# A change to a kernel

A Trainium2 kernel in raw Bass. Each change is traced through the code before it is run; then its result is given, and at the end why.

## The inputs

The reference program's inputs, by name, type and shape:

~~~text
L0_attn_x: float32 [4, 512, 256]
L0_attn_W_q: float32 [256, 256]
L0_attn_W_kv: float32 [256, 256]
L0_attn_W_o: float32 [256, 256]
L0_ffn_router_w: float32 [8, 256]
L0_ffn_w1: float32 [8, 256, 64]
L0_ffn_w2: float32 [8, 64, 256]
L0_ffn_w3: float32 [8, 256, 64]
L1_attn_Wq: float32 [256, 256]
L1_attn_bq: float32 [256]
L1_attn_Wk: float32 [256, 256]
L1_attn_bk: float32 [256]
L1_attn_Wv: float32 [256, 256]
L1_attn_bv: float32 [256]
L1_attn_Wg: float32 [256, 256]
L1_attn_bg: float32 [256]
L1_ffn_gate_w: float32 [256, 8]
L1_ffn_w1: float32 [8, 256, 1024]
L1_ffn_b1: float32 [8, 1024]
L1_ffn_w2: float32 [8, 1024, 256]
L1_ffn_b2: float32 [8, 256]
L1_ffn_wd: float32 [8, 256, 32]
L1_ffn_wu: float32 [8, 32, 256]
L1_ffn_sw1: float32 [256, 1024]
L1_ffn_sb1: float32 [1024]
L1_ffn_sw2: float32 [1024, 256]
L1_ffn_sb2: float32 [256]
L1_ffn_swd: float32 [256, 32]
L1_ffn_swu: float32 [32, 256]
~~~

## The kernel

This version passes the check below. Parts that the changes do not touch are left out, as marked.

~~~python
from contextlib import ExitStack
import numpy as np
import concourse.bass as bass
from concourse import mybir
ALU = mybir.AluOpType
ACT = mybir.ActivationFunctionType
AX = mybir.AxisListType
F32, F16, BF16, U32 = mybir.dt.float32, mybir.dt.float16, mybir.dt.bfloat16, mybir.dt.uint32
P = 128
NSEQ, SEQ, D = 4, 512, 256
# ... lines 11 to 16 stand in the diff
FF0 = 64
C0 = E * FF0 // P
HID = 1024
HC = HID // P
RANK = 32
CAP = int(T * 1.25 / E)
SLOTS = 2 * CAP
ST = SLOTS // P
WS = 64.0
LORA = 3 * RANK
LROWS = LORA + 2
UNITS = HC + 1
EPS = 1e-5
EARLY = 2
U0, M0 = EARLY * UNITS, EARLY * TPS
# ... lines 32 to 43 left out
    def next(self):
        self.done += 1
        return self.trip * self.per + (self.base + self.done)
def build(nc, a, out):
    ctx = ExitStack()
    with ctx:
        def sb(name, shape, dt):
            return ctx.enter_context(nc.sbuf_tensor(name, shape, dt))
        x = sb("x", [P, NT, D], F32)
        s = sb("s", [P, NT, D], F32)
        xTh = sb("xTh", [P, KC, T], F16)
        xTl = sb("xTl", [P, KC, T], F16)
        big = [sb(f"big{k}", [P, NT * D], F32) for k in range(3)]
        toks = [r[:, :].rearrange("p (t d) -> p t d", t=NT) for r in big]
        xn = toks[0]
        aq = toks[0]
        kvn = toks[1]
        ffn = toks[2]
        w1p = [big[1 - q][:, 0:2048].bitcast(F16).rearrange("p (h k f) -> p h k f", h=2, k=KC) for q in range(2)]
        w2p = [big[1 - q][:, 2048:4096].bitcast(F16).rearrange("p (h c d) -> p h c d", h=2, c=HC) for q in range(2)]
        ybuf = sb("ybuf", [P, 2560], F32)
        xTb = ybuf[:, 0:2048].bitcast(BF16).rearrange("p (k t) -> p k t", k=KC)
# ... lines 66 to 69 left out
        wp0 = hlf[:, 0:2048].rearrange("p (h k f) -> p h k f", h=2, k=KC)
# ... lines 71 to 73 left out
        g3T = hh[:, C0:HC, :].rearrange("p c n -> p (c n)")[0:3 * E, 0:T].bitcast(BF16)
        early = sb("early", [P, 5120], F32)
        natural = early[:, 0:2048].rearrange("p (k f) -> p k f", k=KC)
        wqkv = early[:, 2048:3072].rearrange("p (k f) -> p k f", k=KC)
        woT = early[:, 3072:3584].rearrange("p (k f) -> p k f", k=KC)
        dft = early[:, 3584:4096].rearrange("p (k f) -> p k f", k=KC)
        idft = early[:, 4096:4608].rearrange("p (k f) -> p k f", k=KC)
# ... lines 81 to 96 left out
        work = sb("work", [P, 2560], F32)
        cw = work[:, 0:512].rearrange("p (k d) -> p k d", k=KC)
# ... lines 99 to 107 left out
        wuf = big[2][0:LROWS, 0:2304].rearrange("p (e d) -> p e d", e=E + 1)
        wut = big[2][0:LROWS, 2304:3456].bitcast(F16).rearrange("p (e d) -> p e d", e=E + 1)
        wdf = big[2][:, 3456:4032].rearrange("p (k e r) -> p k e r", k=KC, e=E + 1)
# ... lines 111 to 113 left out
        wus = sb("wus", [LROWS, E + 1, D], F16)
        wdh = sb("wdh", [P, E + 1, KC, LORA], F16)
        wdl = sb("wdl", [P, E + 1, KC, LORA], F16)
# ... lines 117 to 121 left out
        ident = sb("ident", [P, P], F32)
# ... lines 123 to 133 left out
        mv = sb("mv", [P, NT, 2], F32)
        var = sb("var", [P, NT], F32)
        sd = sb("sd", [P, NT], F32)
        rstd = sb("rstd", [P, NT], F32)
        lg = sb("lg", [P, NT, E], F32)
        mx = sb("mx", [P, 2, NT], F32)
        rk = sb("rk", [P, 2, NT], F32)
        gt = sb("gt", [P, 4, NT], F32)
        oh = sb("oh", [P, NT, 2, E], F32)
        sflat = s[:, :, :].rearrange("p t d -> p (t d)")
        lg2 = sflat[:, 0:128].rearrange("p (t e) -> p t e", t=NT)
        cand = sflat[:, 128:256].rearrange("p (t e) -> p t e", t=NT)
        gate = sflat[:, 256:384].rearrange("p (t e) -> p t e", t=NT)
        gateb = sflat[:, 384:512].rearrange("p (t e) -> p t e", t=NT)
        g3f = sflat[:, 512:896].rearrange("p (t c e) -> p t c e", t=NT, c=3)
        g3 = sflat[:, 896:1088].bitcast(BF16).rearrange("p (t c e) -> p t c e", t=NT, c=3)
        pos = ybuf[:, 0:256].rearrange("p (t k e) -> p t k e", t=NT, k=2)
        tot = ybuf[:, 256:512].rearrange("p (t c) -> p t c", t=NT)
        base = ybuf[:, 512:768].rearrange("p (t c) -> p t c", t=NT)
        te = ybuf[:, 768:896].bitcast(F16).rearrange("p (t k e) -> p t k e", t=NT, k=2)
        pk = ybuf[:, 896:928].rearrange("p (t k) -> p t k", t=NT)
        keep = ybuf[:, 928:960].rearrange("p (t k) -> p t k", t=NT)
        slotf = ybuf[:, 960:992].rearrange("p (t k) -> p t k", t=NT)
        eb8 = ybuf[:, 1024:1280].rearrange("p (t k e) -> p t k e", t=NT, k=2)
# ... lines 158 to 160 left out
        idx = sb("idx", [P, ST, E], U32)
        idxc = [sb(f"idxc{q}", [P, ST], U32) for q in range(2)]
        pfx = [sb(f"pfx{q}", [P, D], F32) for q in range(2)]
        bank = [ctx.enter_context(nc.psum_tensor(f"bank{k}", [P, 512], F32)) for k in range(8)]
        xs_dram = nc.dram_tensor("xs_rows", (T, 2 * D), F16, kind="Internal").ap()
        y_dram = nc.dram_tensor("y_rows", (E * SLOTS, D), F32, kind="Internal").ap()
# ... lines 167 to 173 stand in the diff
        s_router_in = sem("router_in")
        s_pk_ready = sem("pk_ready")
# ... lines 176 to 179 left out
        s_prep = sem("prep")
# ... lines 181 to 186 left out
        s_fold_ready = sem("fold_ready")
        s_fold_hi = sem("fold_hi")
        s_fold_lo = sem("fold_lo")
        s_cw_set = sem("cw_set")
        s_stats_ready = sem("stats_ready")
        s_var_ready = sem("var_ready")
        s_sd_ready = sem("sd_ready")
        s_xn_ready = sem("xn_ready")
# ... lines 195 to 200 stand in the diff
        s_gT_ready = sem("gT_ready")
        s_gT_set = sem("gT_set")
# ... lines 203 to 209 left out
        s_s0_ready = sem("s0_ready")
# ... lines 211 to 215 left out
        s_silu0 = sem("silu0")
# ... lines 217 to 237 left out
        s_dve_link = sem("dve_link")
        s_pool_link = sem("pool_link")
# ... lines 240 to 246 left out
        s_s_set = sem("s_set")
        s_x1_used = sem("x1_used")
        s_x3_rounded = sem("x3_rounded")
        s_y0_set = sem("y0_set")
# ... lines 251 to 254 left out
        s_hf_split = sem("hf_split")
        s_hi_ready = sem("hi_ready")
        s_xT_lo = sem("xT_lo")
        s_spectra = sem("spectra")
        s_zT_copied = sem("zT_copied")
# ... lines 260 to 262 left out
        free = {
            "cum_ready": 1,
            "y0_ready": 1,
            "y_ready": 1,
            "z_made": 2,
            "s_set": 2,
# ... lines 269 to 290 left out
        def _(sp):
# ... lines 292 to 295 left out
            sp.sem_inc(s_s_set, free["s_set"])
            sp.sem_inc(s_x1_used, free["x1_used"])
            sp.sem_inc(s_x3_rounded, free["x3_rounded"])
            sp.sem_inc(s_y0_set, free["y0_set"])
# ... lines 300 to 303 left out
            sp.sem_inc(s_hf_split, free["hf_split"])
            sp.sem_inc(s_hi_ready, free["hi_ready"])
            sp.sem_inc(s_xT_lo, free["xT_lo"])
            sp.sem_inc(s_spectra, free["spectra"])
            sp.sem_inc(s_zT_copied, free["zT_copied"])
            sp.sem_inc(s_hg_ready, free["hg_ready"])
# ... lines 310 to 318 stand in the diff
            sp.dma_start(woT, kp(a["w_oT"])).then_inc(s_qkv_in, 16)
            sp.dma_start(idft, kp(a["idft"])).then_inc(s_qkv_in, 16)
# ... lines 321 to 363 left out
        def _(pool):
# ... lines 365 to 387 left out
            g.tensor_copy(ffn0, natural).then_inc(s_prep, 1)
            g.tensor_scalar(wuf, wuf, WS, None, ALU.mult).then_inc(s_pool_link, 1)
            pool.wait_ge(s_pool_link, link.next())
            g.tensor_copy(wut, wuf).then_inc(s_pool_link, 1)
# ... lines 392 to 410 stand in the diff
                def tile(k):
                    return kvn[:, bass.ds(t + k, 1), :].rearrange("p o d -> p (o d)")
                pool.wait_ge(made, t + 2 + (free["spectra"], 0)[layer])
                apart(pool)
                pool.wait_ge(s_cum_ready, t + layer * NT + free["cum_ready"])
# ... lines 416 to 422 left out
            with pool.Fori(0, NSEQ) as b:
                link.enter(b, TPS)
                prefix(b, 0)
                for j in range(TPS):
                    pool.wait_ge(s_z_made, b * TPS + (j + 1) + free["z_made"])
                    apart(pool)
                    g.tensor_tensor(zb[:, j, NH:P], zb[:, j, NH:P], zb[:, j, P + NH:D], ALU.subtract).then_inc(s_pool_link, 1)
                    pool.wait_ge(s_pool_link, link.next())
# ... lines 431 to 436 stand in the diff
            g.tensor_copy(wa1[:, 0, :, :].rearrange("p k f -> p (k f)"), stA[:, :]).then_inc(s_pool_link, 1)
            pool.wait_ge(s_pool_link, link.next())
            g.tensor_tensor(wa1[:, 1, :, :].rearrange("p k f -> p (k f)"), stA[:, :],
                            wa1[:, 0, :, :].rearrange("p k f -> p (k f)"), ALU.subtract).then_inc(s_wa_split, 1)
            with pool.Fori(0, NSEQ) as b:
                seq = bass.ts(b, TPS)
# ... lines 443 to 503 left out
        def _(pe):
            mm = nc.tensor.matmul
            def split_mm(dst, lh, ll, rh, rl, start, stop):
                mm(dst, lh, rh, start=start, stop=False)
                mm(dst, lh, rl, start=False, stop=False)
# ... lines 509 to 528 stand in the diff
                        last = nc.tensor.transpose(bank[t % TPS][:, k * P:(k + 1) * P], xn[:, t, k * P:(k + 1) * P],
                                                   ident[:, :])
                    last.then_inc(s_xT_ready, 1)
            def router(layer, k0):
                for t in range(NT):
                    for k in range(KC):
                        last = split_mm(bank[k0][:, t * E:(t + 1) * E], tok(t, k, xTh), tok(t, k, xTl),
                                        rwh[:, layer, k, :], rwl[:, layer, k, :], k == 0, k == KC - 1)
                last.then_inc(s_logits_ready, 1)
            def cumulate(b, j, layer):
# ... lines 539 to 544 left out
                ins = mm(dst, tri[:, :], tile(t), start=True, stop=(j == 0))
                if j == 1:
                    ins = mm(dst, ones[:, :], tile(t - 1), start=False, stop=True)
                elif j > 1:
                    pe.wait_ge(s_pfx_ready, b * 2 + (layer * 2 * NSEQ + j - 1))
                    ins = mm(dst, ones[:, :], pfx[j - 2][:, :], start=False, stop=True)
# ... lines 551 to 557 stand in the diff
            pe.wait_ge(s_fold_lo, 2)
            pe.wait_ge(s_cw_set, 1)
            with pe.Fori(0, NSEQ) as b:
                for j in range(TPS):
                    t = b * TPS + j
                    pe.wait_ge(s_spectra, t + (1 - TPS) + free["spectra"])
                    for k in range(KC):
# ... lines 565 to 577 stand in the diff
                    pe.wait_ge(s_z_ready, t + 1)
                    pe.wait_ge(s_zT_copied, t - 1 + free["zT_copied"])
                    for k in range(KC):
                        last = nc.tensor.transpose(bank[2 + j % 2][:, k * P:(k + 1) * P],
                                                   zb[:, j, k * P:(k + 1) * P], ident[:, :])
                    last.then_inc(s_zT_ready, 1)
                def project(j):
# ... lines 585 to 587 left out
                    for k in range(KC):
                        last = mm(bank[4 + j % 2][:, 0:D], zT[j % 2][:, k, :], cw[:, k, :],
# ... lines 590 to 599 left out
                project(1)
                turn(3)
# ... lines 602 to 607 stand in the diff
                cols = slice(b * SEQ, (b + 1) * SEQ)
                pe.wait_ge(s_x1_used, n - 1 + free["x1_used"])
                for k in range(KC):
                    mm(bank[n % 2][:, :], ffn0[:, k, c * P:(c + 1) * P], xTb[:, k, cols], start=(k == 0), stop=(k == KC - 1))
                pe.wait_ge(s_x3_rounded, n - 1 + free["x3_rounded"])
                for k in range(KC):
                    last = mm(bank[2 + n % 2][:, :], ffn0[:, k, E * FF0 + c * P:E * FF0 + (c + 1) * P], xTb[:, k, cols],
# ... lines 615 to 620 left out
            def down(b):
                pe.wait_ge(s_hg_ready, b * C0 + C0 + free["hg_ready"])
                for h in range(2):
                    pe.wait_ge(s_y0_set, b * 2 + (h - 1) + free["y0_set"])
                    for j in (2 * h, 2 * h + 1):
                        for c in range(C0):
                            last = mm(bank[6 + h][:, (j % 2) * D:(j % 2 + 1) * D], hg[b % 2][:, c, j * P:(j + 1) * P],
                                      ffn0b[:, c, :], start=(c == 0), stop=(c == C0 - 1))
                    last.then_inc(s_y0_ready, 1)
            for n in range(NSEQ * C0 + 1):
# ... lines 631 to 634 left out
                if n >= C0 + 2 and n % C0 == 2:
                    down(n // C0 - 1)
            down(NSEQ - 1)
# ... lines 638 to 644 stand in the diff
            ohf = oh[:, :, :, :].rearrange("p t k e -> p (t k e)")
            pe.wait_ge(s_prob_sub, 1)
            mm(bank[5][:, 0:2 * E * NT], tri[:, :], ohf, start=True, stop=True)
            mm(bank[5][:, 2 * E * NT:4 * E * NT], ones[:, :], ohf, start=True, stop=True).then_inc(s_counts_ready, 1)
            pe.wait_ge(s_y0_set, 2 * NSEQ + free["y0_set"])
            with pe.Fori(0, NSEQ) as b:
                def project1(j):
                    t = b * TPS + j
                    pe.wait_ge(s_qg_made, t - 1 + free["qg_made"])
                    for w in range(2):
# ... lines 655 to 657 left out
                        for k in range(KC):
                            last = split_mm(dst, tok(t, k, xTh), tok(t, k, xTl), wa1[:, 0, k, cs], wa1[:, 1, k, cs],
# ... lines 660 to 666 left out
            def first_layer(n0, rhs_h, rhs_l, cols, e, w1, between=None):
                for u in range(UNITS):
                    pe.wait_ge(s_hi_ready, n0 + (u - 2) + free["hi_ready"])
                    for k in range(KC):
                        if u < HC:
                            wh, wl, m = w1[:, 0, k, u * P:(u + 1) * P], w1[:, 1, k, u * P:(u + 1) * P], P
                        else:
                            wh = wdh[:, bass.ds(e, 1), k, :].rearrange("p o r -> p (o r)")
                            wl = wdl[:, bass.ds(e, 1), k, :].rearrange("p o r -> p (o r)")
                            m = LORA
                        last = split_mm(bank[u % 3][0:m, 0:cols], wh, wl, rhs_h(k), rhs_l(k), k == 0, k == KC - 1)
                    last.then_inc(s_unit_ready, 1)
                    if between and u < ST:
# ... lines 680 to 697 stand in the diff
                pe.wait_ge(s_xgT_set, e * ST + (c - 1) + free["xgT_set"])
                for m in range(4):
                    last = nc.tensor.transpose(bank[3 + (q * ST + c) % 2][:, m * 64:(m + 1) * 64].bitcast(F16),
                                               xg[q][:, c, m * P:(m + 1) * P], ident16[:, :])
                last.then_inc(s_xgT_ready, 1)
            def expert(e, q, following):
                pe.wait_ge(s_xgT_set, e * ST + ST + free["xgT_set"])
                pe.wait_ge(s_w1_lo, e + 2)
                n0 = e * (2 * UNITS) + U0
                for h in range(2):
                    ns = slice(h * CAP, (h + 1) * CAP)
# ... lines 709 to 715 stand in the diff
            pe.wait_ge(s_prep, 2)
            pe.wait_ge(s_pos_copied, 1)
            pe.wait_ge(s_cum_used, NT + free["cum_used"])
            shared(0, 0, 0, w1p[1], w2p[1])
# ... lines 720 to 723 left out
            for c, parts in spans:
                for k, lo, hi, row in parts:
                    for t in range(NT):
                        last = mm(bank[4][row:row + hi - lo, c * E:(c + 1) * E], onehot[:, t, k, lo:hi], te[:, t, k, :],
# ... lines 728 to 743 left out
        def _(act):
            link = Links()
            fn = nc.scalar.activation
            def copy(dst, src, **kw):
                return fn(dst, src, ACT.Copy, **kw)
# ... lines 749 to 755 left out
            for q in range(2):
                act.dma_start(abf[q:q + 1, :], a["b_attn"]).then_inc(s_small_in, 16)
                act.dma_start(wuf[LORA + q:LORA + q + 1, :, :], a["b2"]).then_inc(s_small_in, 16)
            act.dma_start(b1[:, :, :], a["b1"]).then_inc(s_small_in, 16)
            for k in range(KC):
                act.dma_start(wdf[:, k, :, :], a["wd"][:, bass.ts(k, P), :].rearrange("e p r -> p e r")).then_inc(s_small_in, 16)
            for q in range(3):
# ... lines 763 to 786 stand in the diff
                        t = b * TPS + j
                        act.wait_ge(s_proj_ready, t + 1)
                        fn(sq[j % 2], bank[4 + j][:, :], ACT.Square).then_inc(s_squares, 1)
                    if j > 0:
# ... lines 791 to 800 stand in the diff
                        act.wait_ge(s_zT_ready, t + 1)
                        act.wait_ge(s_s_set, t - 1 + free["s_set"])
                        copy(zT[j % 2], bank[2 + j % 2][:, 0:D].rearrange("p (k n) -> p k n", k=KC)).then_inc(s_zT_copied, 1)
                    if j > 0:
# ... lines 805 to 812 stand in the diff
                    act.wait_ge(s_up_ready, n + 1)
                    act.wait_ge(s_hg_ready, n - 3 + free["hg_ready"])
                    copy(x3b[:, c, :], bank[2 + n % 2][:, :]).then_inc(s_x3_rounded, 1)
                    act.wait_ge(s_x1_used, n + 1 + free["x1_used"])
                    fn(eb[:, c, :], x1b[:, c, :], ACT.Exp, scale=-1.0).then_inc(s_exp_ready, 1)
                if 0 < n <= NSEQ * C0:
                    c = (n - 1) % C0
                    act.wait_ge(s_den_ready, n)
                    fn(lnb[:, c % 2, :], eb[:, c, :], ACT.Ln).then_inc(s_act_link, 1)
                    act.wait_ge(s_act_link, link.next())
# ... lines 823 to 846 stand in the diff
            copy(ybuf[:, 0:4 * E * NT], bank[5][:, :]).then_inc(s_pos_copied, 1)
# ... lines 848 to 890 left out
            for n, b in enumerate(FINAL):
# ... lines 892 to 895 left out
                seq = ffn[:, b * TPS:(b + 1) * TPS, :]
                fn(seq, seq, ACT.Silu).then_inc(s_silu1, 1)
        @block.vector
        def _(dve):
            link = Links()
            v = nc.vector
            def statistics(b, layer):
                for j in range(TPS):
# ... lines 904 to 942 stand in the diff
                    v.reduce_max(mx[:, k, :], src, axis=AX.X).then_inc(s_dve_link, 1)
                    dve.wait_ge(s_dve_link, link.next())
                    v.tensor_tensor(cand, src, bcast(mx[:, k, :], [P, NT, E]), ALU.is_equal).then_inc(s_dve_link, 1)
                    dve.wait_ge(s_dve_link, link.next())
                    v.tensor_tensor(cand, cand, rev, ALU.mult).then_inc(s_dve_link, 1)
                    dve.wait_ge(s_dve_link, link.next())
                    v.reduce_max(rk[:, k, :], cand, axis=AX.X).then_inc(s_dve_link, 1)
                    dve.wait_ge(s_dve_link, link.next())
                    v.tensor_tensor(oh[:, :, k, :], rev, bcast(rk[:, k, :], [P, NT, E]), ALU.is_equal).then_inc(s_dve_link, 1)
                    dve.wait_ge(s_dve_link, link.next())
# ... lines 953 to 986 stand in the diff
                for j in range(TPS + 1):
                    if j < TPS:
                        t = b * TPS + j
                        dve.wait_ge(s_squares, t + 1)
                        v.tensor_reduce(nrm[:, 0, bass.ds(t, 1), :].rearrange("p o (w h) -> p (o w) h", w=2),
                                              sq[j % 2].rearrange("p (w k h) -> p w h k", w=2, h=NH), AX.X, ALU.add).then_inc(s_sumsq, 1)
                    if j > 0:
# ... lines 994 to 997 left out
                        for w, dst in ((0, aq), (1, kvn)):
                            r = nrm[:, 2, bass.ds(t, 1), w * NH:(w + 1) * NH].to_broadcast([P, D // NH, NH])
                            ins = v.tensor_tensor(dst[:, bass.ds(t, 1), :].rearrange("p o (k h) -> p (o k) h", h=NH),
                                                  bank[4 + j - 1][:, w * D:(w + 1) * D].rearrange("p (k h) -> p k h", h=NH),
# ... lines 1002 to 1008 stand in the diff
                    dve.wait_ge(s_zT_copied, t - 3 + free["zT_copied"])
                    cum = bank[j % 2]
                    q = aq[:, bass.ds(t, 1), :].rearrange("p o d -> p (o d)")
# ... lines 1012 to 1026 stand in the diff
                    v.tensor_copy(x1b[:, n % C0, :], bank[n % 2][:, :]).then_inc(s_x1_used, 1)
                if 0 < n <= NSEQ * C0:
                    c = (n - 1) % C0
                    dve.wait_ge(s_exp_ready, n)
                    v.tensor_scalar(eb[:, c, :], eb[:, c, :], 1.0e18, 1.0, ALU.min, ALU.add).then_inc(s_den_ready, 1)
                if n > 1:
                    b, c = divmod(n - 2, C0)
                    dve.wait_ge(s_recip_ready, n - 1)
                    v.tensor_tensor(x1b[:, c, :], x1b[:, c, :], rb[:, c, :], ALU.mult).then_inc(s_dve_link, 1)
                    dve.wait_ge(s_dve_link, link.next())
                    v.tensor_tensor(x3b[:, c, :], x1b[:, c, :], x3b[:, c, :], ALU.mult).then_inc(s_dve_link, 1)
                    dve.wait_ge(s_dve_link, link.next())
                    if c == 0:
# ... lines 1040 to 1051 stand in the diff
                                  bcast(tokid[:, :], [P, NT, 2 * E]), ALU.mult).then_inc(s_te_ready, 1)
            dve.wait_ge(s_prob_exp, 1)
            v.tensor_reduce(gt[:, 0, :], gateb, AX.X, ALU.add).then_inc(s_dve_link, 1)
            dve.wait_ge(s_dve_link, link.next())
            v.reciprocal(pw[:, 0, :], gt[:, 0, :]).then_inc(s_dve_link, 1)
# ... lines 1057 to 1220 left out
    dft = np.zeros((D, D), np.float32)
    idft = np.zeros((D, D), np.float32)
# ... lines 1223 to 1277 left out
~~~

## The check

Each version is built for the chip and then run in the instruction-level simulator with its race detector on. The run must end, and the outputs must be finite and agree with the reference within bounds. A version can fail by a data race, a semaphore race, a deadlock, NaN or inf, wrong values, a read of memory that it has not written, or a refusal by the build. The simulator fills memory that was never written with NaN and refuses most reads of bytes that still belong to an earlier tile.

## Change 1, to the kernel above

~~~diff
--- before.py
+++ after.py
@@ -11,6 +11,7 @@
 T = NSEQ * SEQ
 NT = T // P
 TPS = SEQ // P
+HT = NT // 2
 KC = D // P
 NH = 16
 E = 8
@@ -167,7 +168,7 @@
         def sem(name):
             return ctx.enter_context(nc.semaphore(name))
         s_consts_in = sem("consts_in")
-        s_x_in = sem("x_in")
+        s_x_in = [sem(f"x_in{h}") for h in range(2)]
         s_qkv_in = sem("qkv_in")
         s_ffn0_in = sem("ffn0_in")
         s_small_in = sem("small_in")
@@ -195,6 +196,7 @@
         s_xT_ready = sem("xT_ready")
         s_xT_hi = sem("xT_hi")
         s_logits_ready = sem("logits_ready")
+        s_lg_set = sem("lg_set")
         s_gate_diff = sem("gate_diff")
         s_gate_exp = sem("gate_exp")
         s_gate_parts = sem("gate_parts")
@@ -310,9 +312,9 @@
             sp.sem_inc(s_xgT_ready, free["xgT_ready"])
             for q in range(2):
                 sp.sem_inc(s_y_stored[q], free["y_stored"])
-            with sp.Fori(0, NSEQ) as b:
-                sp.dma_start(x[:, bass.ts(b, TPS), :],
-                             a["x"][bass.ts(b, SEQ), :].rearrange("(j p) d -> p j d", p=P)).then_inc(s_x_in, 16)
+            for h in range(2):
+                sp.dma_start(x[:, h * HT:(h + 1) * HT, :],
+                             a["x"][h * HT * P:(h + 1) * HT * P, :].rearrange("(j p) d -> p j d", p=P)).then_inc(s_x_in[h], 16)
             sp.dma_start(wqkv[:, :, 0:D], kp(a["w_q"])).then_inc(s_qkv_in, 16)
             sp.dma_start(wqkv[:, :, D:2 * D], kp(a["w_kv"])).then_inc(s_qkv_in, 16)
             sp.dma_start(dft, kp(a["dft"])).then_inc(s_qkv_in, 16)
@@ -392,19 +394,7 @@
             pool.wait_ge(s_pool_link, link.next())
             g.tensor_scalar(wut, wut, masks[0:LROWS, 0:1], None, ALU.mult).then_inc(s_pool_link, 1)
             pool.wait_ge(s_pool_link, link.next())
-            g.tensor_tensor(wus[:, :, :], wuf, wut, ALU.subtract)
-            g.tensor_scalar(wdf, wdf, WS, None, ALU.mult).then_inc(s_pool_link, 1)
-            pool.wait_ge(s_pool_link, link.next())
-            for k in range(KC):
-                for r in range(3):
-                    ins = g.tensor_copy(wdh[:, :, k, r * RANK:(r + 1) * RANK], wdf[:, k, :, :])
-            ins.then_inc(s_pool_link, 1)
-            pool.wait_ge(s_pool_link, link.next())
-            for k in range(KC):
-                for r in range(3):
-                    rs = slice(r * RANK, (r + 1) * RANK)
-                    ins = g.tensor_tensor(wdl[:, :, k, rs], wdf[:, k, :, :], wdh[:, :, k, rs], ALU.subtract)
-            ins.then_inc(s_prep, 1)
+            g.tensor_tensor(wus[:, :, :], wuf, wut, ALU.subtract).then_inc(s_prep, 1)
             def prefix(b, layer):
                 made = (s_spectra, s_kvprod)[layer]
                 t = b * TPS
@@ -431,6 +421,18 @@
                     apart(pool)
                     g.tensor_tensor(zb[:, j, P + NH:D], uv[:, j, 0, NH:P], uv[:, j, 1, NH:P], ALU.add).then_inc(s_z_ready, 1)
             link.leave(NSEQ * TPS)
+            g.tensor_scalar(wdf, wdf, WS, None, ALU.mult).then_inc(s_pool_link, 1)
+            pool.wait_ge(s_pool_link, link.next())
+            for k in range(KC):
+                for r in range(3):
+                    ins = g.tensor_copy(wdh[:, :, k, r * RANK:(r + 1) * RANK], wdf[:, k, :, :])
+            ins.then_inc(s_pool_link, 1)
+            pool.wait_ge(s_pool_link, link.next())
+            for k in range(KC):
+                for r in range(3):
+                    rs = slice(r * RANK, (r + 1) * RANK)
+                    ins = g.tensor_tensor(wdl[:, :, k, rs], wdf[:, k, :, :], wdh[:, :, k, rs], ALU.subtract)
+            ins.then_inc(s_prep, 1)
             pool.wait_ge(s_stA_in, 16)
             g.tensor_scalar(stA[:, :], stA[:, :], WS, None, ALU.mult).then_inc(s_pool_link, 1)
             pool.wait_ge(s_pool_link, link.next())
@@ -509,20 +511,8 @@
                 return mm(dst, ll, rh, start=False, stop=stop)
             def tok(t, k, m):
                 return m[:, k, bass.ts(t, P)]
-            pe.wait_ge(s_qkv_in, 5 * 16)
-            for k in range(KC):
-                for w in range(2):
-                    for f in range(KC):
-                        last = mm(bank[5 + k][:, w * D:(w + 1) * D], wqkv[:, f, w * D + k * P:w * D + (k + 1) * P],
-                                  dft[:, f, :], start=(f == 0), stop=(f == KC - 1))
-            last.then_inc(s_fold_ready, 1)
-            for k in range(KC):
-                for f in range(KC):
-                    last = mm(bank[7][:, k * D:(k + 1) * D], idft[:, f, k * P:(k + 1) * P], woT[:, f, :],
-                              start=(f == 0), stop=(f == KC - 1))
-            last.then_inc(s_fold_ready, 1)
-            def transpose_xn(layer):
-                for t in range(NT):
+            def transpose_xn(layer, h):
+                for t in range(h * HT, (h + 1) * HT):
                     pe.wait_ge(s_xn_ready, t + layer * NT + 1)
                     pe.wait_ge(s_xT_lo, t + layer * NT + 1 - TPS + free["xT_lo"])
                     for k in range(KC):
@@ -551,7 +541,20 @@
                 ins.then_inc(s_cum_ready, 1)
             pe.wait_ge(s_consts_in, 8 * 16)
             pe.wait_ge(s_ones_set, 2)
-            transpose_xn(0)
+            transpose_xn(0, 0)
+            pe.wait_ge(s_qkv_in, 5 * 16)
+            for k in range(KC):
+                for w in range(2):
+                    for f in range(KC):
+                        last = mm(bank[5 + k][:, w * D:(w + 1) * D], wqkv[:, f, w * D + k * P:w * D + (k + 1) * P],
+                                  dft[:, f, :], start=(f == 0), stop=(f == KC - 1))
+            last.then_inc(s_fold_ready, 1)
+            for k in range(KC):
+                for f in range(KC):
+                    last = mm(bank[7][:, k * D:(k + 1) * D], idft[:, f, k * P:(k + 1) * P], woT[:, f, :],
+                              start=(f == 0), stop=(f == KC - 1))
+            last.then_inc(s_fold_ready, 1)
+            transpose_xn(0, 1)
             pe.wait_ge(s_xT_lo, NT + free["xT_lo"])
             pe.wait_ge(s_router_split, 1)
             router(0, 0)
@@ -565,13 +568,8 @@
                         last = split_mm(bank[4 + j][:, :], tok(t, k, xTh), tok(t, k, xTl),
                                         wp0[:, 0, k, :], wp0[:, 1, k, :], k == 0, k == KC - 1)
                     last.then_inc(s_proj_ready, 1)
-            pe.wait_ge(s_gate_parts, 1)
-            for t in range(NT):
-                last = nc.tensor.transpose(bank[t // TPS][0:3 * E, (t % TPS) * P:(t % TPS + 1) * P],
-                                           g3f[:, t, :, :].rearrange("p c e -> p (c e)"), ident[:, :])
-            last.then_inc(s_gT_ready, 1)
-            pe.wait_ge(s_gT_set, TPS)
             pe.wait_ge(s_spectra, NT + free["spectra"])
+            pe.wait_ge(s_lg_set, 1)
             with pe.Fori(0, NSEQ) as b:
                 def turn(j):
                     t = b * TPS + j
@@ -602,6 +600,13 @@
                 project(2)
                 project(3)
             pe.wait_ge(s_s_set, NT + free["s_set"])
+            pe.wait_ge(s_zT_copied, NT + free["zT_copied"])
+            pe.wait_ge(s_gate_parts, 1)
+            for t in range(NT):
+                last = nc.tensor.transpose(bank[t // TPS][0:3 * E, (t % TPS) * P:(t % TPS + 1) * P],
+                                           g3f[:, t, :, :].rearrange("p c e -> p (c e)"), ident[:, :])
+            last.then_inc(s_gT_ready, 1)
+            pe.wait_ge(s_gT_set, TPS)
             pe.wait_ge(s_prep, 1)
             def up(n):
                 b, c = divmod(n, C0)
@@ -638,7 +643,8 @@
             pe.wait_ge(s_hg_ready, NT + free["hg_ready"])
             pe.wait_ge(s_x3_rounded, NT + free["x3_rounded"])
             pe.wait_ge(s_x1_used, NT + free["x1_used"])
-            transpose_xn(1)
+            for h in range(2):
+                transpose_xn(1, h)
             pe.wait_ge(s_xT_lo, 2 * NT + free["xT_lo"])
             router(1, 4)
             pe.wait_ge(s_wa_split, 1)
@@ -680,18 +686,20 @@
                         between(u)
             def second_layer(m0, tiles, w2, e, units, parity):
                 for c in range(tiles):
-                    pe.wait_ge(s_hf_split, units(c) + free["hf_split"])
                     pe.wait_ge(s_y_set, m0 + (c - 1) + free["y_set"])
                     dst = bank[5 + parity(c)][:, 0:D]
                     ns = slice(c * P, (c + 1) * P)
                     for u in range(HC):
+                        if c in (0, CAP // P):
+                            pe.wait_ge(s_hf_split, units(c) + (u + 1) + free["hf_split"])
                         split_mm(dst, hh[:, u, ns], hl[:, u, ns], w2[:, 0, u, :], w2[:, 1, u, :], u == 0, False)
+                    pe.wait_ge(s_hf_split, units(c) + UNITS + free["hf_split"])
                     ins = mm(dst, a3[:, ns], wus[:, bass.ds(e, 1), :].rearrange("p o d -> p (o d)"),
                              start=False, stop=True)
                     ins.then_inc(s_y_ready, 1)
             def shared(b, n0, m0, w1, w2):
                 first_layer(n0, lambda k: xTh[:, k, bass.ts(b, SEQ)], lambda k: xTl[:, k, bass.ts(b, SEQ)], SEQ, E, w1)
-                second_layer(m0, TPS, w2, E, lambda c: n0 + UNITS, lambda c: c % 2)
+                second_layer(m0, TPS, w2, E, lambda c: n0, lambda c: c % 2)
             def turn_gathered(e, q, c):
                 if c == 0:
                     pe.wait_ge(s_gathered[q], (e - q) * (8 * ST) + 16 * ST)
@@ -709,7 +717,7 @@
                     turn = (lambda c: turn_gathered(e + 1, 1 - q, c)) if following and h == 1 else None
                     first_layer(n0 + h * UNITS, lambda k: xgT[q][:, 0, k, ns], lambda k: xgT[q][:, 1, k, ns], CAP, e, w1p[q], turn)
                 pe.wait_ge(s_w2_lo, e + 2)
-                second_layer(e * ST + M0, ST, w2p[q], e, lambda c: n0 + (UNITS if (c + 1) * P <= CAP else 2 * UNITS),
+                second_layer(e * ST + M0, ST, w2p[q], e, lambda c: n0 + (0 if (c + 1) * P <= CAP else UNITS),
                              lambda c: (q * ST + c) % 2)
             pe.wait_ge(s_w1_lo, 1)
             pe.wait_ge(s_w2_lo, 1)
@@ -763,24 +771,28 @@
                 act.dma_start(wuf[q * RANK:(q + 1) * RANK, :, :], a["wu"].rearrange("e r d -> r e d")).then_inc(s_small_in, 16)
             tables = nc.scalar.preload_act_table_set
             tables("sqrt_and_others")
-            act.wait_ge(s_fold_ready, 1)
-            for k in range(KC):
-                copy(wp0[:, 0, k, :], bank[5 + k][:, :]).then_inc(s_fold_hi, 1)
-            act.wait_ge(s_fold_ready, 2)
-            copy(cw, bank[7][:, :].rearrange("p (k d) -> p k d", k=KC)).then_inc(s_cw_set, 1)
-            def layer_norm(layer):
-                act.wait_ge(s_var_ready, layer + 1)
-                fn(sd[:, :], var[:, :], ACT.Sqrt).then_inc(s_sd_ready, 1)
-                for t in range(NT):
-                    act.wait_ge(s_xT_ready, layer * NT + t + 1)
-                    src = bank[t % TPS][:, 0:D].rearrange("p (k n) -> p k n", k=KC)
-                    if layer == 0:
-                        copy(xTb[:, :, t * P:(t + 1) * P], src)
-                    copy(xTh[:, :, t * P:(t + 1) * P], src).then_inc(s_xT_hi, 1)
-            layer_norm(0)
-            act.wait_ge(s_gate_diff, 1)
-            fn(gt[:, 1, :], gt[:, 0, :], ACT.Exp, scale=1.0 / WS).then_inc(s_gate_exp, 1)
-            tables("sqrt_and_others")
+            def deviations(layer, h):
+                half = slice(h * HT, (h + 1) * HT)
+                act.wait_ge(s_var_ready, 2 * layer + h + 1)
+                fn(sd[:, half], var[:, half], ACT.Sqrt).then_inc(s_sd_ready, 1)
+            def high(layer, t):
+                act.wait_ge(s_xT_ready, layer * NT + t + 1)
+                src = bank[t % TPS][:, 0:D].rearrange("p (k n) -> p k n", k=KC)
+                if layer == 0:
+                    copy(xTb[:, :, t * P:(t + 1) * P], src)
+                copy(xTh[:, :, t * P:(t + 1) * P], src).then_inc(s_xT_hi, 1)
+            def fold_high():
+                act.wait_ge(s_fold_ready, 1)
+                for k in range(KC):
+                    copy(wp0[:, 0, k, :], bank[5 + k][:, :]).then_inc(s_fold_hi, 1)
+                act.wait_ge(s_fold_ready, 2)
+                copy(cw, bank[7][:, :].rearrange("p (k d) -> p k d", k=KC)).then_inc(s_cw_set, 1)
+            for h in range(2):
+                deviations(0, h)
+                for t in range(h * HT, (h + 1) * HT):
+                    high(0, t)
+                if h == 0:
+                    fold_high()
             with act.Fori(0, NSEQ) as b:
                 for j in range(TPS + 1):
                     if j < TPS:
@@ -791,10 +803,7 @@
                         t = b * TPS + (j - 1)
                         act.wait_ge(s_sumsq, t + 1)
                         fn(nrm[:, 1, bass.ds(t, 1), :], nrm[:, 0, bass.ds(t, 1), :], ACT.Sqrt).then_inc(s_norms, 1)
-            act.wait_ge(s_gT_ready, 1)
-            for b in range(NSEQ):
-                copy(g3T[:, b * SEQ:(b + 1) * SEQ], bank[b][0:3 * E, :]).then_inc(s_gT_set, 1)
-            with act.Fori(0, NSEQ) as b:
+            def spectra_out(b):
                 for j in range(TPS + 1):
                     if j < TPS:
                         t = b * TPS + j
@@ -805,8 +814,15 @@
                         t = b * TPS + (j - 1)
                         act.wait_ge(s_s0_ready, t + 1)
                         copy(s[:, bass.ds(t, 1), :].rearrange("p o d -> p (o d)"), bank[4 + (j - 1) % 2][:, 0:D]).then_inc(s_s_set, 1)
-            act.wait_ge(s_prep, 2)
+            spectra_out(0)
             tables("natural_log_exp_and_others")
+            act.wait_ge(s_gate_diff, 1)
+            fn(gt[:, 1, :], gt[:, 0, :], ACT.Exp, scale=1.0 / WS).then_inc(s_gate_exp, 1)
+            with act.Fori(1, NSEQ) as b:
+                spectra_out(b)
+            act.wait_ge(s_gT_ready, 1)
+            for b in range(NSEQ):
+                copy(g3T[:, b * SEQ:(b + 1) * SEQ], bank[b][0:3 * E, :]).then_inc(s_gT_set, 1)
             for n in range(NSEQ * C0 + 4):
                 if n < NSEQ * C0:
                     c = n % C0
@@ -823,24 +839,36 @@
                     fn(rb[:, c, :], lnb[:, c % 2, :], ACT.Exp, scale=-1.0).then_inc(s_recip_ready, 1)
                 if n >= C0 + 3 and n % C0 == 3:
                     b = n // C0 - 1
+                    if b == NSEQ - 1:
+                        tables("sqrt_and_others")
+                        deviations(1, 0)
+                    if b == 0:
+                        act.wait_ge(s_prep, 2)
+                    if b == NSEQ - 1:
+                        act.wait_ge(s_prep, 3)
+                    if b % 2 == 1:
+                        tables("silu_and_others")
+                        act.wait_ge(s_y0_set, 2 * b + free["y0_set"])
+                        seq = ffn[:, (b - 1) * TPS:b * TPS, :]
+                        fn(seq, seq, ACT.Silu).then_inc(s_silu0, 1)
                     for h in range(2):
                         act.wait_ge(s_y0_ready, b * 2 + (h + 1) + free["y0_ready"])
-                        copy(ffn[:, b * TPS + 2 * h:b * TPS + 2 * h + 2, :],
-                             bank[6 + h][:, :].rearrange("p (t d) -> p t d", t=2)).then_inc(s_y0_set, 1)
-                    if b % 2 == 1:
-                        act.wait_ge(s_y0_set, 2 * (b + 1) + free["y0_set"])
-                        tables("silu_and_others")
-                        for seq in (ffn[:, (b - 1) * TPS:b * TPS, :], ffn[:, b * TPS:(b + 1) * TPS, :]):
-                            fn(seq, seq, ACT.Silu).then_inc(s_silu0, 1)
-                        if b < NSEQ - 1:
-                            tables("natural_log_exp_and_others")
+                        ins = fn(ffn[:, b * TPS + 2 * h:b * TPS + 2 * h + 2, :],
+                                 bank[6 + h][:, :].rearrange("p (t d) -> p t d", t=2), ACT.Silu if b % 2 else ACT.Copy)
+                        ins.then_inc(s_y0_set, 1)
+                    if b == 1:
+                        tables("natural_log_exp_and_others")
             def split_high(n, q):
                 act.wait_ge(s_stA_in, n * 16 + 32)
                 copy(w1p[q][:, 0, :, :].rearrange("p k f -> p (k f)"), stA[:, :], scale=WS).then_inc(s_w1_hi, 1)
                 act.wait_ge(s_stB_in, n * 16 + 16)
                 copy(w2p[q][:, 0, :, :].rearrange("p k f -> p (k f)"), stB[:, :], scale=WS).then_inc(s_w2_hi, 1)
             tables("sqrt_and_others")
-            layer_norm(1)
+            for t in range(HT):
+                high(1, t)
+            deviations(1, 1)
+            for t in range(HT, NT):
+                high(1, t)
             act.wait_ge(s_prob_sub, 1)
             fn(gateb, lg2, ACT.Exp, scale=1.0 / WS).then_inc(s_prob_exp, 1)
             act.wait_ge(s_counts_ready, 1)
@@ -904,39 +932,36 @@
                     ins = v.bn_stats(stt[:, bass.ds(b * TPS + j, 1), :].rearrange("p o c -> p (o c)"),
                                      x[:, bass.ds(b * TPS + j, 1), :].rearrange("p o d -> p (o d)"))
                 ins.then_inc(s_stats_ready, 1)
-            def layer_norm(layer):
-                dve.wait_ge(s_stats_ready, (layer + 1) * NSEQ)
-                for t in range(NT):
+            def variances(layer, h):
+                half = slice(h * HT, (h + 1) * HT)
+                dve.wait_ge(s_stats_ready, layer * NSEQ + (h + 1) * NSEQ // 2)
+                for t in range(h * HT, (h + 1) * HT):
                     ins = v.bn_aggr(mv[:, t, :], stt[:, t, :])
                 ins.then_inc(s_dve_link, 1)
                 dve.wait_ge(s_dve_link, link.next())
-                v.tensor_scalar(var[:, :], mv[:, :, 1], EPS, None, ALU.add).then_inc(s_var_ready, 1)
-                dve.wait_ge(s_sd_ready, layer + 1)
-                v.reciprocal(rstd[:, :], sd[:, :]).then_inc(s_dve_link, 1)
+                v.tensor_scalar(var[:, half], mv[:, half, 1], EPS, None, ALU.add).then_inc(s_var_ready, 1)
+            def scales(layer, h):
+                half = slice(h * HT, (h + 1) * HT)
+                dve.wait_ge(s_sd_ready, 2 * layer + h + 1)
+                v.reciprocal(rstd[:, half], sd[:, half]).then_inc(s_dve_link, 1)
                 dve.wait_ge(s_dve_link, link.next())
-                for i in range(NT + 2):
-                    if i < NT:
-                        v.tensor_scalar(xn[:, i, :], x[:, i, :], mv[:, i, 0:1], rstd[:, i:i + 1],
-                                        ALU.subtract, ALU.mult).then_inc(s_xn_ready, 1)
-                    if i > 1:
-                        t = i - 2
-                        dve.wait_ge(s_xT_hi, layer * NT + t + 1)
-                        v.tensor_tensor(xTl[:, :, t * P:(t + 1) * P],
-                                        bank[t % TPS][:, 0:D].rearrange("p (k n) -> p k n", k=KC),
-                                        xTh[:, :, t * P:(t + 1) * P], ALU.subtract).then_inc(s_xT_lo, 1)
-                    if layer == 0 and i == 1:
-                        dve.wait_ge(s_fold_hi, 2)
-                        for k in range(KC):
-                            v.tensor_tensor(wp0[:, 1, k, :], bank[5 + k][:, :], wp0[:, 0, k, :],
-                                            ALU.subtract).then_inc(s_fold_lo, 1)
+            def normalise(t):
+                v.tensor_scalar(xn[:, t, :], x[:, t, :], mv[:, t, 0:1], rstd[:, t:t + 1],
+                                ALU.subtract, ALU.mult).then_inc(s_xn_ready, 1)
+            def low(layer, t):
+                dve.wait_ge(s_xT_hi, layer * NT + t + 1)
+                v.tensor_tensor(xTl[:, :, t * P:(t + 1) * P],
+                                bank[t % TPS][:, 0:D].rearrange("p (k n) -> p k n", k=KC),
+                                xTh[:, :, t * P:(t + 1) * P], ALU.subtract).then_inc(s_xT_lo, 1)
             def bcast(m, shape):
                 return m.unsqueeze(2).to_broadcast(shape)
-            def top2(layer, k0):
+            def logits(layer, k0):
+                dve.wait_ge(s_logits_ready, layer + 1)
+                v.tensor_copy(lg[:, :, :], bank[k0][:, 0:NT * E].rearrange("p (t e) -> p t e", t=NT)).then_inc(s_lg_set, 1)
+            def top2(layer):
+                dve.wait_ge(s_lg_set, layer + 1)
                 if layer == 0:
                     dve.wait_ge(s_consts_in, 16 * 8)
-                dve.wait_ge(s_logits_ready, layer + 1)
-                v.tensor_copy(lg[:, :, :], bank[k0][:, 0:NT * E].rearrange("p (t e) -> p t e", t=NT)).then_inc(s_dve_link, 1)
-                dve.wait_ge(s_dve_link, link.next())
                 rev = rev8[:, :].unsqueeze(1).to_broadcast([P, NT, E])
                 for k in range(2):
                     src = lg[:, :, :] if k == 0 else lg2
@@ -953,34 +978,30 @@
                     if k == 0:
                         v.scalar_tensor_tensor(lg2, oh[:, :, 0, :], -3.0e38, lg[:, :, :], ALU.mult, ALU.add).then_inc(s_dve_link, 1)
                         dve.wait_ge(s_dve_link, link.next())
-            dve.wait_ge(s_x_in, 16 * NSEQ)
-            with dve.Fori(0, NSEQ) as b:
+            dve.wait_ge(s_x_in[0], 16)
+            with dve.Fori(0, NSEQ // 2) as b:
                 statistics(b, 0)
-            layer_norm(0)
-            top2(0, 0)
-            v.tensor_tensor(gt[:, 0, :], mx[:, 1, :], mx[:, 0, :], ALU.subtract).then_inc(s_gate_diff, 1)
-            dve.wait_ge(s_gate_exp, 1)
-            v.tensor_scalar(gt[:, 2, :], gt[:, 1, :], 1.0, None, ALU.add).then_inc(s_dve_link, 1)
-            dve.wait_ge(s_dve_link, link.next())
-            v.reciprocal(gt[:, 2, :], gt[:, 2, :]).then_inc(s_dve_link, 1)
-            dve.wait_ge(s_dve_link, link.next())
-            v.tensor_tensor(gt[:, 3, :], gt[:, 1, :], gt[:, 2, :], ALU.mult).then_inc(s_dve_link, 1)
-            dve.wait_ge(s_dve_link, link.next())
-            v.tensor_tensor(gate, oh[:, :, 0, :], bcast(gt[:, 2, :], [P, NT, E]), ALU.mult)
-            v.tensor_tensor(gateb, oh[:, :, 1, :], bcast(gt[:, 3, :], [P, NT, E]), ALU.mult).then_inc(s_dve_link, 1)
-            dve.wait_ge(s_dve_link, link.next())
-            v.tensor_tensor(gate, gate, gateb, ALU.add).then_inc(s_dve_link, 1)
-            dve.wait_ge(s_dve_link, link.next())
-            for c in range(3):
-                v.tensor_copy(g3[:, :, c, :], gate).then_inc(s_dve_link, 1)
-                dve.wait_ge(s_dve_link, link.next())
-                ins = v.tensor_copy(g3f[:, :, c, :], g3[:, :, c, :])
-                if c < 2:
-                    ins.then_inc(s_dve_link, 1)
-                    dve.wait_ge(s_dve_link, link.next())
-                    v.tensor_tensor(gate, gate, g3f[:, :, c, :], ALU.subtract).then_inc(s_dve_link, 1)
-                    dve.wait_ge(s_dve_link, link.next())
-            ins.then_inc(s_gate_parts, 1)
+            variances(0, 0)
+            dve.wait_ge(s_x_in[1], 16)
+            with dve.Fori(NSEQ // 2, NSEQ) as b:
+                statistics(b, 0)
+            scales(0, 0)
+            for i in range(HT + 2):
+                if i < HT:
+                    normalise(i)
+                if i > 1:
+                    low(0, i - 2)
+            variances(0, 1)
+            dve.wait_ge(s_fold_hi, 2)
+            for k in range(KC):
+                v.tensor_tensor(wp0[:, 1, k, :], bank[5 + k][:, :], wp0[:, 0, k, :], ALU.subtract).then_inc(s_fold_lo, 1)
+            scales(0, 1)
+            for i in range(HT, NT + 2):
+                if i < NT:
+                    normalise(i)
+                if i > HT + 1:
+                    low(0, i - 2)
+            logits(0, 0)
             dve.wait_ge(s_prep, 1)
             with dve.Fori(0, NSEQ) as b:
                 link.enter(b, TPS)
@@ -1002,7 +1023,7 @@
                                                   r, ALU.mult)
                         ins.then_inc(s_spectra, 1)
             link.leave(NT)
-            with dve.Fori(0, NSEQ) as b:
+            def products(b):
                 for j in range(TPS):
                     t = b * TPS + j
                     dve.wait_ge(s_cum_ready, t + 1 + free["cum_ready"])
@@ -1012,15 +1033,45 @@
                     v.tensor_tensor(uv[:, j, 0, :], q[:, 0:P], cum[:, P:D], ALU.mult)
                     v.tensor_tensor(uv[:, j, 1, :], q[:, P:D], cum[:, 0:P], ALU.mult)
                     v.tensor_tensor(zb[:, j, :], q, cum[:, 0:D], ALU.mult).then_inc(s_z_made, 1)
+            products(0)
+            top2(0)
+            v.tensor_tensor(gt[:, 0, :], mx[:, 1, :], mx[:, 0, :], ALU.subtract).then_inc(s_gate_diff, 1)
+            products(1)
+            dve.wait_ge(s_gate_exp, 1)
+            v.tensor_scalar(gt[:, 2, :], gt[:, 1, :], 1.0, None, ALU.add).then_inc(s_dve_link, 1)
+            dve.wait_ge(s_dve_link, link.next())
+            v.reciprocal(gt[:, 2, :], gt[:, 2, :]).then_inc(s_dve_link, 1)
+            dve.wait_ge(s_dve_link, link.next())
+            v.tensor_tensor(gt[:, 3, :], gt[:, 1, :], gt[:, 2, :], ALU.mult).then_inc(s_dve_link, 1)
+            dve.wait_ge(s_dve_link, link.next())
+            v.tensor_tensor(gate, oh[:, :, 0, :], bcast(gt[:, 2, :], [P, NT, E]), ALU.mult)
+            v.tensor_tensor(gateb, oh[:, :, 1, :], bcast(gt[:, 3, :], [P, NT, E]), ALU.mult).then_inc(s_dve_link, 1)
+            dve.wait_ge(s_dve_link, link.next())
+            v.tensor_tensor(gate, gate, gateb, ALU.add).then_inc(s_dve_link, 1)
+            dve.wait_ge(s_dve_link, link.next())
+            for c in range(3):
+                v.tensor_copy(g3[:, :, c, :], gate).then_inc(s_dve_link, 1)
+                dve.wait_ge(s_dve_link, link.next())
+                ins = v.tensor_copy(g3f[:, :, c, :], g3[:, :, c, :])
+                if c < 2:
+                    ins.then_inc(s_dve_link, 1)
+                    dve.wait_ge(s_dve_link, link.next())
+                    v.tensor_tensor(gate, gate, g3f[:, :, c, :], ALU.subtract).then_inc(s_dve_link, 1)
+                    dve.wait_ge(s_dve_link, link.next())
+            ins.then_inc(s_gate_parts, 1)
+            with dve.Fori(2, NSEQ) as b:
+                products(b)
             dve.wait_ge(s_s0_ready, NT)
             def add_layer(b):
                 seq = slice(b * TPS, (b + 1) * TPS)
-                dve.wait_ge(s_silu0, b + 1)
+                if b % 2 == 0:
+                    dve.wait_ge(s_silu0, b // 2 + 1)
+                else:
+                    dve.wait_ge(s_y0_set, 2 * (b + 1) + free["y0_set"])
                 v.tensor_tensor(ffn[:, seq, :], ffn[:, seq, :], s[:, seq, :], ALU.mult).then_inc(s_dve_link, 1)
                 dve.wait_ge(s_dve_link, link.next())
                 v.tensor_tensor(x[:, seq, :], x[:, seq, :], ffn[:, seq, :], ALU.add).then_inc(s_dve_link, 1)
                 dve.wait_ge(s_dve_link, link.next())
-                statistics(b, 1)
             for n in range(NSEQ * C0 + 2):
                 if n < NSEQ * C0:
                     dve.wait_ge(s_up_ready, n + 1)
@@ -1040,12 +1091,31 @@
                         dve.wait_ge(s_y0_ready, max(b - 1, 0) * 2 + free["y0_ready"])
                     dve.wait_ge(s_gate_up, n - 1)
                     v.tensor_tensor(hg[b % 2][:, c, :], x3b[:, c, :], bank[4 + n % 2][:, :], ALU.mult).then_inc(s_hg_ready, 1)
-                if n in (3 * C0 + 1, 3 * C0 + 2):
-                    add_layer(n - 3 * C0 - 1)
+                if n in (3 * C0 + 1, 3 * C0 + 3):
+                    add_layer((n - 3 * C0) // 2)
+                if n in (3 * C0 + 2, 3 * C0 + 4):
+                    statistics((n - 3 * C0) // 2 - 1, 1)
+            variances(1, 0)
+            scales(1, 0)
+            for t in range(HT):
+                normalise(t)
             add_layer(2)
+            statistics(2, 1)
+            for t in range(TPS):
+                low(1, t)
             add_layer(3)
-            layer_norm(1)
-            top2(1, 4)
+            statistics(3, 1)
+            variances(1, 1)
+            for t in range(TPS, HT):
+                low(1, t)
+            scales(1, 1)
+            for i in range(HT, NT + 2):
+                if i < NT:
+                    normalise(i)
+                if i > HT + 1:
+                    low(1, i - 2)
+            logits(1, 4)
+            top2(1)
             ohf = oh[:, :, :, :].rearrange("p t k e -> p t (k e)")
             v.tensor_tensor(lg2, lg[:, :, :], bcast(mx[:, 0, :], [P, NT, E]), ALU.subtract).then_inc(s_prob_sub, 1)
             v.tensor_tensor(te.rearrange("p t k e -> p t (k e)"), ohf,
~~~

### Trace

1. Hunks in order.
 - `HT = 8` is added; `s_x_in` becomes a two-entry list; `s_lg_set` is new.
 - The `x` load becomes two DMAs of 8 tiles.
 - Pool: the `wus` op now increments `s_prep`; the `wdf`, `wdh`, `wdl` block moves behind the `zb` loop and gives a third `s_prep`.
 - PE: `transpose_xn(layer, h)`; the fold (banks 5, 6, 7) moves between the halves.
 - PE: the gate transposes (`g3f`, banks 0-3) move behind the `turn`/`project` loop; `s_lg_set` is waited on before that loop.
 - PE: `second_layer` waits on `s_hf_split` per unit.
 - ACT: `deviations`, `high`, `fold_high`; `spectra_out(0)` is peeled, the gate Exp follows it, and the `g3T` copies follow all the spectra. The down tail has new `s_prep`, Silu and table steps.
 - DVE: half-wise `variances`, `scales`, `normalise`, `low`. `logits` is split from `top2`, which moves behind `products(0)`; the gate arithmetic moves behind `products(1)`. The `add_layer` and `statistics` tail is rearranged.

2. Load of `x`. `s_x_in[0]` and `s_x_in[1]` each receive one 16, and DVE waits for 16 on each. The Trainium skill's DMA page asks for one semaphore per in-flight slot and the full 16. Half 0 is tiles 0-7, rows 0-1023, which `dve.Fori(0, NSEQ // 2)` reads. Closed.

3. Variances. `variances(layer, h)` waits for `layer*4 + (h+1)*2`: 2, 4, 6, 8. `statistics` increments once per sequence. `var_ready` rises 1, 2, 3, 4 and `deviations` waits for `2*layer + h + 1`, the same numbers. `sd_ready` matches too. Closed.

4. First-layer start, possible cycle? DVE normalises 0-7 and runs `low(0, 0..7)`. ACT runs `high` 0-7 and then `fold_high`. PE transposes 0-7, then folds after `s_qkv_in`. DVE gives `var_ready` 2 before waiting for `s_fold_hi` 2, so ACT's `deviations(0, 1)` can run. PE tile 8 waits for `xT_lo` of tile 4, already given. No cycle. The fold uses banks 5-7 and the transposes banks 0-3, so the banks are disjoint.

5. `router(0, 0)` leaves logits in bank 0. `logits(0, 0)` copies them to `lg` and increments `s_lg_set`. PE waits for `s_lg_set` 1 before its `cumulate` loop, while projection uses banks 4-7. Bank 0 is free in time. Closed.

6. Pool's `s_prep`: 1 is `ffn0`, 2 is `wus`, 3 is `wdl`. Does ACT overwrite `big[2]` too early? A sequence of `ffn` takes 1024 columns; b=3 covers 3072-4095. `wdf` is 3456-4031, so only b=3 touches it, and ACT waits for `s_prep` 3 there. `wuf` and `wut` end at 3455 and are last read by the `wus` op, covered by 2. PE still waits for only `s_prep` 2 before `shared`, which reads `wdh` and `wdl`. It has earlier waited for `s_wa_split` 1, whose producer follows the `wdl` op in Pool's stream. The printed code relies on the last op of a group standing for the group, so that closes only as far as Pool completion is treated as in order. It is a lesser question, met much later.

7. The moved `top2`. Where do its temporaries live? `sflat = s[:, :, :].rearrange("p t d -> p (t d)")`. `lg2` is columns 0-127, `cand` 128-255, `gate` 256-383, `gateb` 384-511, `g3f` 512-895, and `g3` 896-1087. One tile of `s` has D = 256 columns. So `lg2` and `cand` are exactly tile 0, `gate` and `gateb` are tile 1, `g3f` and `g3` lie in tiles 2 and 3, and the end of `g3` lies in tile 4.

8. Who else writes those bytes in this window? ACT in `spectra_out(b)`: `copy(s[:, bass.ds(t, 1), :]..., bank[4 + (j - 1) % 2][:, 0:D]).then_inc(s_s_set, 1)`. For b = 0 it writes tiles 0-3, and for b = 1 tile 4 onward.

9. Before the change the order held. DVE ran `top2` and the gate chain to `s_gate_parts`; PE transposed `g3f`; ACT waited for `s_gT_ready` 1 and made the `g3T` copies before its spectra loop began. So the scratch was dead before the first write of an `s` tile.

10. Does the new order keep that? The DVE stream is `products(0)`, `top2(0)`, `s_gate_diff`, `products(1)`, gate chain, `s_gate_parts`. The ACT stream is `spectra_out(0)`, table load, wait for `s_gate_diff` 1, Exp, `Fori(1, NSEQ)`, and only then `s_gT_ready`.
 ACT's write of tile 0 needs `s_s0_ready` 1. That comes from PE's `project(0)`, which needs `zT`, then `s_z_ready` 1 from Pool and `s_z_made` from `products(0)` at j = 0. Nothing there depends on `top2`.

11. Could DVE be held until ACT has written tile 0? `products(0)` at j = 3 waits for `s_zT_copied` at `0 + free["zT_copied"]`, which asks for no copied tile. `top2` waits for `s_lg_set` 1, `s_consts_in`, and its own `s_dve_link`. None of these carries `s_s_set`. So ACT's copy to `s[:, 0, :]` and DVE's writes of `cand` and `lg2` have no path in either direction.

12. Is the overlap only scratch over dead data? `add_layer(0)` later reads `s[:, seq, :]` for tiles 0-3 and multiplies `ffn` by it, so these are live attention results. Even on a schedule where ACT finishes tile 0 first, `lg2` and `cand` replace it. Where DVE is first, ACT can replace `lg2` between its write and the second `reduce_max`.

13. Tiles 1-3. The gate chain writes `gate`, `gateb`, `g3` and `g3f` after `dve.wait_ge(s_gate_exp, 1)`, and ACT issues that Exp after `spectra_out(0)`. Those writes land after the `s` tiles were filled, so the first sequence is overwritten even with a favourable order. The last part of `g3` in tile 4 also meets ACT's b = 1 copy, which follows only the Exp and has no wait on `s_gate_parts`.

14. Remaining places. A cycle through ACT's wait for `s_gate_diff`? DVE reaches it after `products(0)`, which needs no Exp, and before `products(1)`. No cycle. The gate transposes wait for `s_s_set` NT and `s_zT_copied` NT before using banks 0-3. Closed.

15. Layer-1 tail. ACT handles `down` b = 3 at n = 19 and waits for `var_ready` 3. DVE gives it after `add_layer(0)` at n = 13 and `add_layer(1)` at n = 15, which need `silu0` 1 and `y0_set` 4 from ACT's n = 11. `add_layer(2)` needs `silu0` 2, issued before ACT's `y0_ready` wait for b = 3. No cycle. The per-unit `s_hf_split` increments are in left-out lines and come much later.

16. Weighing. The fault in steps 7-13 is unconditional: two engines write `s` columns 0-255 with no ordering path. It is met in the first sequence's attention output, before any output is formed, and the race detector is on. Wrong values would follow, but later. The forecast is a data race between ACT's `s` copy and DVE's `top2` scratch.

Verdict before the run: it fails with a data race (chance of passing: 3 in 100).

### Result

The version failed with a data race.

~~~text
RaceCondition: Single-core race (core 0)
WRITE(s) without proper synchronization with prior op WRITE(s) which is Activation instruction #92, but this WRITE is only synchronized with Activation instructions through #90.
Prior Instruction I-3989 : ACT Activation wait:S[s0_ready]>=1 out=[dt.float32@s_set:[[4096, 128], [1, 256]]] in=[dt.float32@bank4_set:[[512, 128], [1, 256]], 0, 1, 0] func=ActivationFunctionType.Copy  update:S[s_set]++1
Current Instruction I-5365 : DVE TensorTensor wait:S[dve_link]>=21 out=[dt.float32@s_set+128:[[4096, 128], [1, 128]]] in=[dt.float32@lg_set:[[128, 128], [1, 128]], dt.float32@mx_set:[[32, 128], [1, 16], [0, 8]]] op=AluOpType.is_equal  update:S[dve_link]++1
~~~

## Trying a fix

Steps 7 to 13 found it. ACT's `s_s0_ready` 1 copy writes tile 0 of `s`; DVE's `is_equal` writes `cand` at `s_set+128`, synchronized only through Activation #90, not #92. The repair can give layer 0's scratch other storage; `big[2]` columns 0-1087 are free after `s_prep` 2.

~~~diff
--- before.py
+++ after.py
@@ -147,6 +147,10 @@
         gate = sflat[:, 256:384].rearrange("p (t e) -> p t e", t=NT)
         gateb = sflat[:, 384:512].rearrange("p (t e) -> p t e", t=NT)
-        g3f = sflat[:, 512:896].rearrange("p (t c e) -> p t c e", t=NT, c=3)
-        g3 = sflat[:, 896:1088].bitcast(BF16).rearrange("p (t c e) -> p t c e", t=NT, c=3)
+        lg20 = big[2][:, 0:128].rearrange("p (t e) -> p t e", t=NT)
+        cand0 = big[2][:, 128:256].rearrange("p (t e) -> p t e", t=NT)
+        gate0 = big[2][:, 256:384].rearrange("p (t e) -> p t e", t=NT)
+        gateb0 = big[2][:, 384:512].rearrange("p (t e) -> p t e", t=NT)
+        g3f = big[2][:, 512:896].rearrange("p (t c e) -> p t c e", t=NT, c=3)
+        g3 = big[2][:, 896:1088].bitcast(BF16).rearrange("p (t c e) -> p t c e", t=NT, c=3)
         pos = ybuf[:, 0:256].rearrange("p (t k e) -> p t k e", t=NT, k=2)
         tot = ybuf[:, 256:512].rearrange("p (t c) -> p t c", t=NT)
@@ -959,5 +963,5 @@
                 dve.wait_ge(s_logits_ready, layer + 1)
                 v.tensor_copy(lg[:, :, :], bank[k0][:, 0:NT * E].rearrange("p (t e) -> p t e", t=NT)).then_inc(s_lg_set, 1)
-            def top2(layer):
+            def top2(layer, lg2, cand):
                 dve.wait_ge(s_lg_set, layer + 1)
                 if layer == 0:
@@ -1035,5 +1039,6 @@
                     v.tensor_tensor(zb[:, j, :], q, cum[:, 0:D], ALU.mult).then_inc(s_z_made, 1)
             products(0)
-            top2(0)
+            dve.wait_ge(s_prep, 2)
+            top2(0, lg20, cand0)
             v.tensor_tensor(gt[:, 0, :], mx[:, 1, :], mx[:, 0, :], ALU.subtract).then_inc(s_gate_diff, 1)
             products(1)
@@ -1045,11 +1050,11 @@
             v.tensor_tensor(gt[:, 3, :], gt[:, 1, :], gt[:, 2, :], ALU.mult).then_inc(s_dve_link, 1)
             dve.wait_ge(s_dve_link, link.next())
-            v.tensor_tensor(gate, oh[:, :, 0, :], bcast(gt[:, 2, :], [P, NT, E]), ALU.mult)
-            v.tensor_tensor(gateb, oh[:, :, 1, :], bcast(gt[:, 3, :], [P, NT, E]), ALU.mult).then_inc(s_dve_link, 1)
-            dve.wait_ge(s_dve_link, link.next())
-            v.tensor_tensor(gate, gate, gateb, ALU.add).then_inc(s_dve_link, 1)
+            v.tensor_tensor(gate0, oh[:, :, 0, :], bcast(gt[:, 2, :], [P, NT, E]), ALU.mult)
+            v.tensor_tensor(gateb0, oh[:, :, 1, :], bcast(gt[:, 3, :], [P, NT, E]), ALU.mult).then_inc(s_dve_link, 1)
+            dve.wait_ge(s_dve_link, link.next())
+            v.tensor_tensor(gate0, gate0, gateb0, ALU.add).then_inc(s_dve_link, 1)
             dve.wait_ge(s_dve_link, link.next())
             for c in range(3):
-                v.tensor_copy(g3[:, :, c, :], gate).then_inc(s_dve_link, 1)
+                v.tensor_copy(g3[:, :, c, :], gate0).then_inc(s_dve_link, 1)
                 dve.wait_ge(s_dve_link, link.next())
                 ins = v.tensor_copy(g3f[:, :, c, :], g3[:, :, c, :])
@@ -1057,5 +1062,5 @@
                     ins.then_inc(s_dve_link, 1)
                     dve.wait_ge(s_dve_link, link.next())
-                    v.tensor_tensor(gate, gate, g3f[:, :, c, :], ALU.subtract).then_inc(s_dve_link, 1)
+                    v.tensor_tensor(gate0, gate0, g3f[:, :, c, :], ALU.subtract).then_inc(s_dve_link, 1)
                     dve.wait_ge(s_dve_link, link.next())
             ins.then_inc(s_gate_parts, 1)
@@ -1116,5 +1121,5 @@
                     low(1, i - 2)
             logits(1, 4)
-            top2(1)
+            top2(1, lg2, cand)
             ohf = oh[:, :, :, :].rearrange("p t k e -> p t (k e)")
             v.tensor_tensor(lg2, lg[:, :, :], bcast(mx[:, 0, :], [P, NT, E]), ALU.subtract).then_inc(s_prob_sub, 1)
~~~

`s_prep` 2 puts the new scratch writes after Pool's last use of `wuf` and `wut`, and columns 0-1087 stop short of `wdf`. ACT writes `ffn` only after `s_gT_ready`, which follows `s_gate_parts` and the reads of `g3f`. Layer 1 keeps its scratch in `s`, and no space is added. The main risks are a left-out view of `big[2]`, a left-out use of `g3`, and a later fault in the rearranged tail or the `s_hf_split` counts. Chance of passing: 72 in 100.

The patched version passed the check.

The pass confirms that moving layer 0's gate scratch off `s` ends the reported race and that nothing else fails the check; the patched version was not run on a chip. It cures the fault. `dve.wait_ge(s_prep, 2)` adds little order: from the third tile on, `products(0)` likely already waits on Pool work behind `wus`. That no left-out line uses these columns of `big[2]`, or `g3`, was a guess. No other place to mend shows.

## Why change 1 failed

The deciding rule comes from the message and the Trainium skill's architecture page: engines run independently, and unsynchronized access to the same memory is a real hazard. The passing kernel was protected by order: ACT's spectra loop came after `act.wait_ge(s_gT_ready, 1)`, and so after `s_gate_parts`. DVE's `top2` and gate chain also stood before `products`, on which `s_s0_ready` depends. The change moved that wait behind the loop and `top2` behind `products(0)`, so neither order was left.

On a chip the fault would do harm. Either order damages something, because `add_layer` multiplies by `s` and the gate chain overwrites its first tiles after `s_gate_exp` (not run).

The trace in hindsight. Steps 7 to 11 decided it, and they hold: scratch columns in tiles 0-4, the old `s_gT_ready` order, and no path between ACT's tile 0 copy and `top2`. Recounted: `g3` ends at column 1087 and tile 4 starts at 1024; ACT handles `down` for b = 3 at n = 19.

Step 11 rested partly on left-out lines: `products(0)` also waits on `s_cum_ready`, and PE's `project` waits are not all printed. The message settles that for tile 0.

Step 6's lesser doubt about `s_prep` and `wdl` stands unchanged in the patched version. Step 15's unseen `s_hf_split` increments also passed there. The pass does not settle the chip.

To carry over. When a block is moved later past another engine's work, list every buffer view it uses as scratch and find who else writes the underlying tensor; here the early wait and DVE's own program order both kept `cand` apart from live tiles of `s`, and the change took both away.
